# A change to a kernel

A Trainium2 kernel in raw Bass. Each change is traced through the code before it is run; then its result is given, and at the end why.

## The inputs

From the reference program:

~~~python
kernel_name = 'mk_vit_tower_d1_tok_img1024_r4_81ce07'
~~~

The reference program's inputs, by name, type and shape:

~~~text
x: float32 [8, 64, 64, 64]
L0_tok_w1: float32 [256, 1024]
L0_tok_b1: float32 [1024]
L0_tok_w2: float32 [1024, 256]
L0_tok_b2: float32 [256]
L0_tok_gamma: float32 [256]
L0_tok_beta: float32 [256]
L0_attn_in_proj_w: float32 [1288, 256]
L0_attn_conv_w: float32 [768, 1, 4]
L0_attn_conv_b: float32 [768]
L0_attn_norm_w: float32 [512]
L0_attn_out_proj_w: float32 [256, 512]
L0_attn_dt_bias: float32 [8]
L0_attn_A_log: float32 [8]
L0_attn_D_param: float32 [8]
L0_ffn_ln_gamma: float32 [256]
L0_ffn_ln_beta: float32 [256]
L0_ffn_fc1_q: int32 [256, 1024]
L0_ffn_fc1_scales: float32 [2, 1024]
L0_ffn_fc1_bias: float32 [1024]
L0_ffn_fc2_q: int32 [1024, 256]
L0_ffn_fc2_scales: float32 [8, 256]
L0_ffn_fc2_bias: float32 [256]
~~~

## The kernel

This version passes the check below. Parts that the changes do not touch are left out, as marked.

~~~python
from contextlib import ExitStack
import concourse.bass as bass
from concourse import mybir
ALU = mybir.AluOpType
ACT = mybir.ActivationFunctionType
F32 = mybir.dt.float32
F32R = mybir.dt.float32r
I32 = mybir.dt.int32
P = 128
EPS = 1e-5
class Count:
    def __init__(self, loop, per, extra):
# ... lines 13 to 30 left out
def at(value):
    return value.loop.register(value) if isinstance(value, Count) else value
def vit_tower(nc, x, tok_w1, tok_b1, tok_w2, tok_b2, tok_gamma, tok_beta, in_proj_w, conv_w, conv_b,
# ... lines 34 to 38 left out
    HID = tok_w1.shape[1]
    DM = tok_w2.shape[1]
    NH = dt_bias.shape[0]
    DI = out_proj_w.shape[1]
    HD = DI // NH
    NS = (conv_w.shape[0] - DI) // 2
    TAPS = conv_w.shape[2]
    HALO = TAPS - 1
    E_ALL = in_proj_w.shape[0]
    T = 2 * P
# ... lines 49 to 51 left out
    NT = HID // P
    KM = DM // P
    KI = DI // P
    NCV = conv_w.shape[0] // P
    RING = 4
    assert CIN * 4 == 2 * P and KM == 2 and NS == P and PER_B == 4 and fc1_q.shape[1] == HID
    ctx = ExitStack()
    with ctx:
        def sb(name, shape, dt=F32):
            return ctx.enter_context(nc.sbuf_tensor(name, shape, dt))
        def sem(name):
            return ctx.enter_context(nc.semaphore(name))
        w1 = [sb(f"w1_{p}", [P, KM, HID], F32R) for p in ("hi", "lo")]
        w2 = [sb(f"w2_{p}", [P, NT, DM], F32R) for p in ("hi", "lo")]
        win = [sb(f"win_{p}", [P, KM, E_ALL], F32R) for p in ("hi", "lo")]
        wout = [sb(f"wout_{p}", [P, KI, DM], F32R) for p in ("hi", "lo")]
        f1 = [sb(f"f1_{p}", [P, KM, HID], F32R) for p in ("hi", "lo")]
        f2 = [sb(f"f2_{p}", [P, NT, DM], F32R) for p in ("hi", "lo")]
        ident = sb("ident", [P, P])
# ... lines 71 to 73 left out
        b1c = sb("b1c", [P, NT])
        fcb = sb("fcb", [P, NT])
        fcb_raw = sb("fcb_raw", [P, NT])
        fcb_part = sb("fcb_part", [P, NT])
        cw = sb("cw", [P, NCV, TAPS])
        cb = sb("cb", [P, NCV])
        nw = sb("nw", [P, KI])
        lng = sb("lng", [P, KM])
        lnb = sb("lnb", [P, KM])
        gam = sb("gam", [P, DM])
        bet = sb("bet", [P, DM])
        b2r = sb("b2r", [P, DM])
        fb2 = sb("fb2", [P, DM])
        dpar = sb("dpar", [P, NH])
        dtb = sb("dtb", [P, 2, NH])
        alog = sb("alog", [P, 2, NH])
        expa = sb("expa", [P, 2, NH])
# ... lines 91 to 93 left out
        ffull = sb("ffull", [P, RING, T])
        hid = [sb(f"hid_{p}", [P, NT, T], F32R) for p in ("hi", "lo")]
        ytok = sb("ytok", [P, 2, DM])
        h1 = sb("h1", [P, 2, 2, DM])
        u = sb("u", [P, 2, DM])
        uT = [sb(f"uT_{p}", [P, KM, T], F32R) for p in ("hi", "lo")]
        raw = sb("raw", [P, NCV, HALO + T])
        acc = sb("acc", [P, 3, T])
        xc = sb("xc", [P, NCV, T])
        sz = sb("sz", [P, 2, DI])
# ... lines 104 to 117 left out
        dmat = sb("dmat", [P, NH, P])
        dlast = sb("dlast", [P, NH])
        S = sb("S", [P, DI])
        yb = sb("yb", [P, 2, DI])
# ... lines 122 to 127 left out
        res = sb("res", [P, 2, 2, DM])
        f = sb("f", [P, 2, DM])
        fT = [sb(f"fT_{p}", [P, KM, T], F32R) for p in ("hi", "lo")]
        ob = sb("ob", [P, 2, DM])
# ... lines 132 to 139 left out
        wide = [bank("wide0"), bank("wide1")]
        tmb = bank("tmb")
        trb = bank("trb")
        bcb = bank("bcb")
        yib = bank("yib")
        yxb = bank("yxb")
# ... lines 146 to 154 stand in the diff
        dequant = sem("dequant")
        w_turned = sem("w_turned")
        w_hi = sem("w_hi")
        w_lo = sem("w_lo")
        beta_product = sem("beta_product")
        fcb_ready = sem("fcb_ready")
# ... lines 161 to 175 left out
        halo_ready = sem("halo_ready")
# ... lines 177 to 260 left out
            return known(k, lambda i: i >= 1)
        def heads(ap):
# ... lines 263 to 276 stand in the diff
                return [[w[:, i, :] for w in w1]]
            if kind == "w2":
                return [[w[:, i * HALF:(i + 1) * HALF, :].rearrange("p k n -> p (k n)") for w in w2]]
            if kind == "win":
                e0, e1 = i * 4 * P, min((i + 1) * 4 * P, E_ALL)
                return [[w[:, k, e0:e1] for w in win] for k in range(KM)]
# ... lines 283 to 290 stand in the diff
            n_parts += len(parts(kind, i))
# ... lines 292 to 332 stand in the diff
        @block.sync
        def _(sp):
            def load_x(j, q):
                if not (isinstance(j, int) and j >= TILES):
                    wait(sp, xs_hi, j - 1)
                    wait(sp, xs_lo, j - 1)
                    if isinstance(j, int):
                        img = j // PER_B
                    else:
                        img = (j - q % PER_B) // PER_B
                    for a in range(2):
                        sp.dma_start(xin[q % 2][a * CIN:(a + 1) * CIN, :].rearrange("c (r w) -> c r w", w=WW),
                                     x_rows[a, img, q % PER_B]).then_inc(x_loaded[q % 2], 16)
# ... lines 346 to 351 stand in the diff
                    for a in range(2):
                        sp.dma_start(xin[q % 2][a * CIN:(a + 1) * CIN, :].rearrange("c (r w) -> c r w", w=WW),
                                     x_rows[a, bass.ds(k.loop.image + 2, 1), q][0]).then_inc(x_loaded[q % 2], 16)
                if has_prev(k):
                    for c in range(2):
                        g = 2 * (k - 1) + c
# ... lines 358 to 371 stand in the diff
                elif kind == "w2":
                    sp.dma_start(dst.rearrange("p (k n) -> p k n", n=DM),
                                 tok_w2[i * HALF * P:(i + 1) * HALF * P, :].rearrange("(k p) n -> p k n", p=P)).then_inc(s, 16)
                elif kind == "win":
                    rows = min(4 * P, E_ALL - i * 4 * P)
                    full = rows // P
                    sp.dma_start(dst[:, 0:full * DM].rearrange("p (k n) -> p k n", n=DM),
# ... lines 379 to 404 stand in the diff
        @block.gpsimd
        def _(pool):
            pool.memset(ident[:, :], 0.0).then_inc(ident_ready, 1)
            pool.memset(ident4[:, :, :], 0.0).then_inc(ident_ready, 1)
            pool.memset(notfirst[:, :], 1.0).then_inc(ident_ready, 1)
            pool.memset(zeros[:, :], 0.0).then_inc(ident_ready, 1)
            pool.memset(S[:, :], 0.0).then_inc(ident_ready, 1)
            pool.memset(mhalf[:, :], -0.5).then_inc(ident_ready, 1)
            pool.wait_ge(ident_ready, 6)
            pool.affine_select(out=ident[:, :], in_=ident[:, :], compare_op=ALU.not_equal, fill=1.0, base=0,
                               pattern=[[-1, P]], channel_multiplier=1).then_inc(ident_ready, 1)
            pool.affine_select(out=ident4[:, :, :], in_=ident4[:, :, :], compare_op=ALU.not_equal, fill=1.0,
                               base=0, pattern=[[0, 4], [-1, P]], channel_multiplier=1).then_inc(ident_ready, 1)
# ... lines 418 to 469 left out
            def residual(k, q, c):
# ... lines 471 to 473 left out
                pool.tensor_tensor(res[:, par, c, :], h2[:, c, :], x3[:, c, :], ALU.add).then_inc(res_steps, 1)
                pool.wait_ge(res_steps, at(2 * g + 1))
                pool.tensor_tensor(res[:, par, c, :], res[:, par, c, :], fb2[:, :], ALU.add).then_inc(res_steps, 1)
            def halo(j, q):
                wait(pool, taps, 3 * NCV * j)
                passed(pool)
                if q % PER_B == 0:
                    pool.memset(raw[:, :, 0:HALO], 0.0).then_inc(halo_ready, 1)
                else:
# ... lines 483 to 488 stand in the diff
                    decay_x(k, 0)
                    add_skip(k, 0)
# ... lines 491 to 506 left out
                if has_scan(k):
                    decay_x(k, 1)
                    skip_x(k, 1)
                    std_x3(k, 0)
# ... lines 511 to 538 stand in the diff
                wait(act, tok1_done, NT * j)
                act.activation(xs[0][:, :, :], xin[q % 2][:, :].rearrange("p (t b) -> p b t", b=2),
                               ACT.Copy).then_inc(xs_hi, 1)
            def x_and_b(k, c):
# ... lines 543 to 548 left out
                act.activation(btm[:, :], yib[:, 0:NS], ACT.Copy).then_inc(btm_done, 1)
# ... lines 550 to 555 left out
            def square(k, c):
# ... lines 557 to 560 left out
                act.activation(sq[:, :], yb[:, c, :], ACT.Square, accum_out=ssum[:, c:c + 1]).then_inc(sq_done, 1)
            def hidden(i, func, bias, done, full, full_done, hi_done, lo_done, hid_free, between):
                for n in range(NT + 1):
                    if n < NT:
                        act.wait_ge(done, at(NT * i + n + 1))
                        wait(act, lo_done, NT * i + n + 1 - RING)
                        act.activation(full[:, n % RING, :], wide[n % 2][:, 0:T], func,
                                       bias=bias[:, n:n + 1]).then_inc(full_done, 1)
                    if n >= 1:
                        if n == 1:
                            wait(act, *hid_free)
                        act.wait_ge(full_done, at(NT * i + n))
                        act.activation(hid[0][:, n - 1, :], full[:, (n - 1) % RING, :], ACT.Copy).then_inc(hi_done, 1)
                    between(n)
# ... lines 575 to 584 stand in the diff
                else:
                    for n in range(NT):
# ... lines 587 to 590 left out
                if has_prev(k):
                    act.wait_ge(fT_done, at(i + 1))
                    wait(act, fc1_done, NT * i)
                    act.activation(fT[0][:, :, :], yxb[:, :].rearrange("p (k t) -> p k t", t=T),
# ... lines 595 to 602 stand in the diff
                if has_next(k):
# ... lines 604 to 611 left out
                if has_next(k):
                    act.wait_ge(halo_ready, at(j + 1))
                    for n in range(NCV):
                        m = NCV * j + n
                        act.wait_ge(xbc_done, at(m + 1))
                        act.activation(raw[:, n, HALO:HALO + T], wide[n % 2][:, 0:T], ACT.Copy).then_inc(raw_done, 1)
                        wait(act, xc_done, m - 2)
                        act.activation(acc[:, n % 3, :], wide[n % 2][:, 0:T], ACT.Identity,
# ... lines 620 to 624 left out
                    for c in range(2):
                        act.wait_ge(z_done, at(2 * j + c + 1))
                        wait(act, gated, 2 * j - 1 + c)
                        act.activation(sz[:, c, :], wide[c][:, :], ACT.Silu).then_inc(sz_done, 1)
# ... lines 629 to 634 stand in the diff
                    act.activation(dex[:, :, :], dab[:, :, :], ACT.Exp, scale=-1.0).then_inc(dt_act, 1)
# ... lines 636 to 639 left out
                    act.activation(dec[:, :, :], da[:, :, :], ACT.Exp, scale=-1.0).then_inc(dt_act, 1)
                    act.preload_act_table_set("gelu_and_others")
            def conv_silu(k, j, n):
# ... lines 643 to 646 left out
                    wait(act, yinter_done, 2 * j)
# ... lines 648 to 653 stand in the diff
        def _(pe):
            def product(dst, pairs):
                n = len(pairs)
                for m, (lhs, rhs) in enumerate(pairs):
                    pe.matmul(dst, lhs[0], rhs[0], start=(m == 0), stop=False)
# ... lines 659 to 691 stand in the diff
                if c == 1:
# ... lines 693 to 699 left out
                for n in range(KI):
                    last = pe.transpose(trb[:, n * P:(n + 1) * P], xc[:, n, t], ident[:, :])
                last.then_inc(xT_done, 1)
                wait(pe, yb_done, g)
                pe.transpose(yib[:, 0:NS], xc[:, KI, t], ident[:, :]).then_inc(bT_done, 1)
# ... lines 705 to 709 left out
            def spread(k, q, c, half):
                g, par = 2 * k + c, q % 2
                wait(pe, scan_done, 2 * g + half)
                for h in range(4):
                    col = decz[:, par, c, half * 4 + h:half * 4 + h + 1]
                    last = pe.transpose(bcb[:, h * P:(h + 1) * P], col.to_broadcast([P, P]), ident[:, :])
                last.then_inc(bcast_done, 1)
            def scan_products(k, c):
# ... lines 718 to 726 left out
                for h in range(NH):
                    if h % 4 == 0:
                        pe.wait_ge(mask_done, at(2 * g + h // 4 + 1))
                    last = pe.matmul(yib[:, h * HD:(h + 1) * HD], dmat[:, h, :], xdt[:, h * HD:(h + 1) * HD],
# ... lines 731 to 737 left out
            def turn_y(k, c):
                g = 2 * k + c
                pe.wait_ge(gated, at(g + 1))
                for n in range(KI):
                    last = pe.transpose(trb[:, n * P:(n + 1) * P], yb[:, c, n * P:(n + 1) * P], ident[:, :])
# ... lines 743 to 761 left out
            def tok2(j, c):
                for m in range(NT):
                    pe.wait_ge(tok_lo, at(NT * j + m + 1))
                    last = product_part(tmb[:, 0:DM], hid, w2, m, c)
                last.then_inc(tok2_done, 1)
            def fc2(i, c):
                for m in range(NT):
                    pe.wait_ge(fc_lo, at(NT * i + m + 1))
                    last = product_part(tmb[:, 0:DM], hid, f2, m, c)
                last.then_inc(fc2_done, 1)
            def product_part(dst, lhs, rhs, m, c):
                for o, (a, b) in enumerate(((0, 0), (0, 1), (1, 0))):
                    last = pe.matmul(dst, lhs[a][:, m, c * P:(c + 1) * P], rhs[b][:, m, :],
                                     start=(m == 0 and o == 0), stop=(m == NT - 1 and o == 2))
                return last
            def turn_pair(dst, src):
                for n in range(KM):
                    for c in range(2):
                        last = pe.transpose(dst[:, n * T + c * P:n * T + (c + 1) * P], src[:, c, n * P:(n + 1) * P],
# ... lines 781 to 792 left out
            def step(k, q):
# ... lines 794 to 796 left out
                for n in range(NT):
                    if has_next(k):
                        if n >= 2:
                            pe.wait_ge(gelu_done, at(NT * j + n - 1))
                        else:
                            wait(pe, sz_done, 2 * j + n - 1)
                        product(wide[n % 2][:, 0:T], [([w[:, m, n * P:(n + 1) * P] for w in w1], [v[:, m, :] for v in xs])
                                                      for m in range(KM)]).then_inc(tok1_done, 1)
# ... lines 805 to 812 left out
                            turn_products(k)
# ... lines 814 to 823 stand in the diff
                if has_prev(k):
                    pe.wait_ge(ya_done, at(2 * k + 1) if has_scan(k) else 2 * TILES)
                    pe.wait_ge(f_done, at(2 * i + 2))
                    turn_pair(yxb, f).then_inc(fT_done, 1)
# ... lines 828 to 833 stand in the diff
                        pe.wait_ge(y_stats, at(10 * j + 6))
# ... lines 835 to 840 stand in the diff
                    if has_prev(k):
                        if n >= 2:
                            pe.wait_ge(silu_done, at(NT * i + n - 1))
                        elif has_next(k):
                            pe.wait_ge(gelu_done, at(NT * j + NT + n - 1))
                        elif has_scan(k):
                            pe.wait_ge(sz_done, 2 * k + n + 1)
                        else:
                            pe.wait_ge(silu_done, NT * i + n - 1)
                        product(wide[n % 2][:, 0:T], [([w[:, m, n * P:(n + 1) * P] for w in f1], [v[:, m, :] for v in fT])
# ... lines 851 to 856 stand in the diff
                    pe.wait_ge(u_done, at(2 * j + 2))
# ... lines 858 to 862 left out
                if has_prev(k):
                    if has_scan(k):
                        pe.wait_ge(h2_stats, at(8 * k + 1))
                    else:
# ... lines 867 to 872 stand in the diff
                    if has_next(k):
                        pe.wait_ge(uT_lo, at(j + 1))
                    else:
                        pe.wait_ge(xtm_done, 2 * k + 2)
# ... lines 877 to 882 stand in the diff
                                       [([v[:, m, c * P:(c + 1) * P] for v in uT], [w[:, m, E_ALL - NH:E_ALL] for w in win])
                                        for m in range(KM)])
                    last.then_inc(dt_done, 1)
# ... lines 886 to 893 left out
                if has_next(k):
                    for n in range(4, NCV):
                        channels(k, j, n)
                    for c in range(2):
                        pe.wait_ge(tap0_done, at(NCV * j + NCV + c - 1))
                        product(wide[c][:, :], [([v[:, m, c * P:(c + 1) * P] for v in uT], [w[:, m, 0:DI] for w in win])
                                                for m in range(KM)]).then_inc(z_done, 1)
                if has_prev(k):
                    if has_scan(k):
                        pe.wait_ge(h2_stats, at(8 * k + 5))
# ... lines 904 to 932 stand in the diff
                                  ALU.subtract).then_inc(lo_done, 1)
            def scan(k, c, half):
                g, hs = 2 * k + c, slice(4 * half, 4 * half + 4)
# ... lines 936 to 939 left out
                dve.tensor_tensor_scan(dmat[:, hs, :].rearrange("p h t -> p (h t)"), bcb[:, :],
                                       ident4[:, :, :].rearrange("p h t -> p (h t)"), 0.0,
                                       ALU.mult, ALU.add).then_inc(scan_done, 1)
            def keep_last(k, c, half):
                g, hs = 2 * k + c, slice(4 * half, 4 * half + 4)
# ... lines 945 to 1048 left out
            def step(k, q):
                j, i = k + 1, k - 1
                for n in range(NT):
# ... lines 1052 to 1055 left out
                    if has_scan(k):
# ... lines 1057 to 1067 left out
                            mask(k, 0, 1)
                        if n == 6:
# ... lines 1070 to 1075 stand in the diff
                    state(k, q, 0)
                if has_next(k):
# ... lines 1078 to 1083 stand in the diff
                if has_prev(k):
                    dve.wait_ge(fT_hi, at(i + 1))
                    dve.tensor_tensor(fT[1][:, :, :], yxb[:, :].rearrange("p (k t) -> p k t", t=T), fT[0][:, :, :],
                                      ALU.subtract).then_inc(fT_lo, 1)
                if has_next(k):
                    make_h1(j, q + 1, 0)
# ... lines 1090 to 1095 stand in the diff
                if has_next(k):
                    make_h1(j, q + 1, 1)
# ... lines 1098 to 1100 left out
                rows = []
                if has_next(k):
                    rows.append(rows_h1(j, q + 1, 1))
# ... lines 1104 to 1109 stand in the diff
                    if has_prev(k):
                        hidden_lo(i, n, ffull, fc_hi, fc_lo)
                    if has_next(k) and n in (1, 4):
                        norm_u(j, q + 1, n // 4)
                    if has_scan(k) and n == 2:
                        scan(k, 1, 1)
# ... lines 1116 to 1121 stand in the diff
                if has_scan(k):
                    own_part(k, 1)
# ... lines 1124 to 1157 left out
            def convolve(j, n):
                seq = 3 * (NCV * j + n)
                for t in range(1, TAPS):
                    for m in (n, n + 1):
# ... lines 1162 to 1167 left out
                        dve.scalar_tensor_tensor(out=acc[:, m % 3, :], in0=raw[:, m, o:o + T],
                                                 scalar=cw[:, m, HALO - t:HALO - t + 1], in1=acc[:, m % 3, :],
                                                 op0=ALU.mult, op1=ALU.add).then_inc(taps, 1)
            def step_bias(j):
                dve.wait_ge(dt_done, at(j + 1))
                dve.tensor_tensor(dtr[:, :, :], bcb[:, 0:2 * NH].rearrange("p (c h) -> p c h", c=2), dtb[:, :, :],
                                  ALU.add).then_inc(dt_vec, 1)
            def time_steps(j, q):
                par = q % 2
                dve.wait_ge(dt_vec, at(4 * j + 1))
# ... lines 1178 to 1183 stand in the diff
                dve.tensor_scalar(decz[:, par, :, :], dec[:, :, :], notfirst[:, 0:1], None,
                                  ALU.mult).then_inc(dt_vec, 1)
            def multiply_up(k):
                dve.wait_ge(decT_done, at(k + 1))
                dve.tensor_tensor_scan(pT[:, :], tmb[0:2 * NH, 0:P], zeros[0:2 * NH, :], 1.0, ALU.mult,
                                       ALU.add).then_inc(pT_done, 1)
            def keep_products(k, q):
# ... lines 1191 to 1196 stand in the diff
        'L0_attn_dt_bias', 'L0_attn_A_log', 'L0_attn_D_param', 'L0_ffn_ln_gamma', 'L0_ffn_ln_beta',
        'L0_ffn_fc1_q', 'L0_ffn_fc1_scales', 'L0_ffn_fc1_bias', 'L0_ffn_fc2_q', 'L0_ffn_fc2_scales',
        'L0_ffn_fc2_bias']
_OUTS = [((8, 1024, 256), 'float32')]
def kernel(**inputs):
# ... lines 1202 to 1207 left out
    for name in _INS:
        a = _np.ascontiguousarray(inputs[name])
        arrays[f"in_{name}_dram"] = a
        args.append(nc.dram_tensor(f"in_{name}_dram", a.shape, _mybir.dt.from_np(a.dtype), kind="ExternalInput").ap())
    for i, (shape, dtype) in enumerate(_OUTS):
        dt = _mybir.dt.from_np(_np.dtype(dtype))
        args.append(nc.dram_tensor(f"out_{i}_dram", shape, dt, kind="ExternalOutput").ap())
# ... lines 1215 to 1218 left out
~~~

## The check

Each version is built for the chip and then run in the instruction-level simulator with its race detector on. The run must end, and the outputs must be finite and agree with the reference within bounds. A version can fail by a data race, a semaphore race, a deadlock, NaN or inf, wrong values, a read of memory that it has not written, or a refusal by the build. The simulator fills memory that was never written with NaN and refuses most reads of bytes that still belong to an earlier tile.

## Change 1, to the kernel above

~~~diff
--- before.py
+++ after.py
@@ -146,9 +146,11 @@
         dsb = bank("dsb")
         waits_passed = sem("waits_passed")
         x_loaded = [sem("x_loaded0"), sem("x_loaded1")]
+        tok_const_loaded = sem("tok_const_loaded")
         const_loaded = sem("const_loaded")
-        w_loaded = [sem("w_loaded0"), sem("w_loaded1")]
-        scale_loaded = [sem("scale_loaded0"), sem("scale_loaded1")]
+        w_loaded = [sem(f"w_loaded{n}") for n in range(8)]
+        fc_loaded = [sem(f"fc_loaded{n}") for n in range(3)]
+        scale_loaded = [sem(f"scale_loaded{n}") for n in range(3)]
         ident_ready = sem("ident_ready")
         const_ready = sem("const_ready")
         expa_ready = sem("expa_ready")
@@ -263,14 +265,11 @@
             return ap.rearrange("p (h d) -> p h d", h=NH)
         def per_head(ap):
             return ap.unsqueeze(2).to_broadcast([P, NH, HD])
-        stage = [dmat[:, :, :].rearrange("p h t -> p (h t)"), yb[:, :, :].rearrange("p c n -> p (c n)")]
-        scale_stage = [h1[:, :, :, :].rearrange("p a c n -> p (a c n)"),
-                       res[:, :, :, :].rearrange("p a c n -> p (a c n)")]
         W1ROWS = tok_w1.rearrange("(c a b) n -> a c b n", a=2, b=2)
         LOADS = []
         LOADS += [("w1", k) for k in range(KM)] + [("w2", k) for k in range(2)]
         LOADS += [("win", k) for k in range(3)] + [("wout", 0)]
-        LOADS += [("f1", k) for k in range(KM)] + [("f2", k) for k in range(2)]
+        LOADS += [("f1", k) for k in range(4)] + [("f2", k) for k in range(4)]
         HALF = NT // 2
         def parts(kind, i):
             if kind == "w1":
@@ -283,8 +282,8 @@
             if kind == "wout":
                 return [[w[:, k, :] for w in wout] for k in range(KI)]
             if kind == "f1":
-                return [[w[:, i, :] for w in f1]]
-            return [[w[:, i * HALF:(i + 1) * HALF, :].rearrange("p k n -> p (k n)") for w in f2]]
+                return [[w[:, i // 2, (i % 2) * 4 * P:(i % 2 + 1) * 4 * P] for w in f1]]
+            return [[w[:, 2 * i:2 * i + 2, :].rearrange("p k n -> p (k n)") for w in f2]]
         FIRST_PART, n_parts = [], 0
         for kind, i in LOADS:
             FIRST_PART.append(n_parts)
@@ -292,41 +291,57 @@
         FIRST_PART.append(n_parts)
         IN_FC = [n for n, (kind, _) in enumerate(LOADS) if kind in ("f1", "f2")]
         TURNED = [n for n, (kind, _) in enumerate(LOADS) if kind in ("win", "wout")]
+        flat2, flat3 = "p a b -> p (a b)", "p a b c -> p (a b c)"
+        stage = [raw[:, :, :].rearrange(flat2)[:, 0:HID], h1[:, :, :, :].rearrange(flat3),
+                 ffull[:, :, :].rearrange(flat2), res[:, :, :, :].rearrange(flat3),
+                 dmat[:, :, :].rearrange(flat2), yb[:, :, :].rearrange(flat2),
+                 xc[:, 0:3, :].rearrange(flat2), sz[:, :, :].rearrange(flat2)]
+        FC_SLOTS = 3
+        for n in range(len(IN_FC)):
+            stage.append([stage[2][:, 0:2 * DM], stage[2][:, 2 * DM:4 * DM],
+                          f[:, :, :].rearrange(flat2)][n % FC_SLOTS])
+        scale_stage = [stage[3][:, 0:2 * DM], stage[3][:, 2 * DM:4 * DM], ob[:, :, :].rearrange(flat2)]
+        turn_banks = [[yxb, yib], [bcb, dsb]]
         def part_source(n, p):
             kind, i = LOADS[n]
-            if kind == "win":
-                width = min(4 * P, E_ALL - i * 4 * P)
-                return wide[p][:, 0:width]
-            if kind == "wout":
-                return wide[p % 2][:, (p // 2) * DM:(p // 2 + 1) * DM]
-            return stage[n % 2]
+            if n in TURNED:
+                banks = turn_banks[TURNED.index(n) % 2]
+                if kind == "win":
+                    return banks[p][:, 0:min(4 * P, E_ALL - i * 4 * P)]
+                return banks[p % 2][:, (p // 2) * DM:(p // 2 + 1) * DM]
+            return stage[n]
         def load_count(n):
-            return 16 * sum(2 if LOADS[m][0] == "w1" or LOADS[m] == ("win", 2) else 1 for m in range(n % 2, n + 1, 2))
+            if n in IN_FC:
+                o = IN_FC.index(n)
+                return fc_loaded[o % FC_SLOTS], 16 * (o // FC_SLOTS + 1)
+            return w_loaded[n], 32 if LOADS[n][0] == "w1" or LOADS[n] == ("win", 2) else 16
         def part_scale(n, p):
             kind, i = LOADS[n]
             if kind == "wout":
                 return nw[:, p:p + 1]
             if kind == "f1":
-                return lng[:, i:i + 1]
+                return lng[:, i // 2:i // 2 + 1]
             return 0.5 if kind == "f2" else 1.0
         block = ctx.enter_context(nc.Block())
+        TOK_CONSTS = [
+            (b1c[:, :], tok_b1.rearrange("(n p) -> p n", p=P)),
+            (b2r[:, :], tok_b2.partition_broadcast(P)),
+            (gam[:, :], tok_gamma.partition_broadcast(P)),
+            (bet[:, :], tok_beta.partition_broadcast(P)),
+        ]
         CONSTS = [
-            (b1c[:, :], tok_b1.rearrange("(n p) -> p n", p=P)),
-            (fcb_raw[:, :], fc1_bias.rearrange("(n p) -> p n", p=P)),
             (cw[:, :, :], conv_w.rearrange("(n p) o k -> p n (o k)", p=P)),
             (cb[:, :], conv_b.rearrange("(n p) -> p n", p=P)),
-            (nw[:, :], norm_w.rearrange("(n p) -> p n", p=P)),
-            (lng[:, :], ln_gamma.rearrange("(n p) -> p n", p=P)),
-            (lnb[:, :], ln_beta.rearrange("(n p) -> p n", p=P)),
-            (gam[:, :], tok_gamma.partition_broadcast(P)),
-            (bet[:, :], tok_beta.partition_broadcast(P)),
-            (b2r[:, :], tok_b2.partition_broadcast(P)),
-            (fb2[:, :], fc2_bias.partition_broadcast(P)),
-            (dpar[:, :], D_param.partition_broadcast(P)),
             (dtb[:, 0, :], dt_bias.partition_broadcast(P)),
             (dtb[:, 1, :], dt_bias.partition_broadcast(P)),
             (alog[:, 0, :], A_log.partition_broadcast(P)),
             (alog[:, 1, :], A_log.partition_broadcast(P)),
+            (nw[:, :], norm_w.rearrange("(n p) -> p n", p=P)),
+            (dpar[:, :], D_param.partition_broadcast(P)),
+            (lng[:, :], ln_gamma.rearrange("(n p) -> p n", p=P)),
+            (lnb[:, :], ln_beta.rearrange("(n p) -> p n", p=P)),
+            (fcb_raw[:, :], fc1_bias.rearrange("(n p) -> p n", p=P)),
+            (fb2[:, :], fc2_bias.partition_broadcast(P)),
         ]
         x_rows = x.rearrange("i c (t r a) w -> a i t c r w", a=2, r=ROWS)
         out_rows = out.rearrange("i (t p) n -> (i t) p n", p=P)
@@ -346,6 +361,9 @@
             def step(k, q):
                 if isinstance(k, int):
                     load_x(k + 4, q)
+                    if k == 0:
+                        for o in range(FC_SLOTS, len(IN_FC)):
+                            load_fc(o)
                 else:
                     wait(sp, xs_hi, k + 3)
                     wait(sp, xs_lo, k + 3)
@@ -358,14 +376,26 @@
                         sp.wait_ge(out_ready, at(g + 1))
                         dst = out_rows[g] if isinstance(k, int) else out_rows[bass.ds(g.loop.image * g.per + g.extra, 1)][0]
                         sp.dma_start(dst, ob[:, c, :]).then_inc(out_stored[c], 16)
-            for j in range(2):
-                load_x(j, j)
-            for n, (kind, i) in enumerate(LOADS):
-                if n >= 2:
-                    sp.wait_ge(w_lo, at(FIRST_PART[n - 1]))
-                if n - 2 in IN_FC and LOADS[n - 2][0] == "f1":
-                    sp.wait_ge(beta_product, at(IN_FC.index(n - 2) + 1))
-                dst, s = stage[n % 2], w_loaded[n % 2]
+            def load_fc(o):
+                n, slot = IN_FC[o], o % FC_SLOTS
+                kind, i = LOADS[n]
+                if o >= FC_SLOTS:
+                    sp.wait_ge(w_lo, FIRST_PART[n - FC_SLOTS + 1])
+                    if o - FC_SLOTS < 4:
+                        sp.wait_ge(beta_product, o - FC_SLOTS + 1)
+                dst, s, sdst = stage[n].bitcast(I32), fc_loaded[slot], scale_stage[slot]
+                if kind == "f1":
+                    rows, cols = slice((i // 2) * P, (i // 2 + 1) * P), slice((i % 2) * 4 * P, (i % 2 + 1) * 4 * P)
+                    sp.dma_start(dst, fc1_q[rows, cols]).then_inc(s, 16)
+                    sp.dma_start(sdst, fc1_scales[i // 2][cols].partition_broadcast(P)).then_inc(scale_loaded[slot], 16)
+                else:
+                    sp.dma_start(dst.rearrange("p (k n) -> p k n", n=DM),
+                                 fc2_q[2 * i * P:2 * (i + 1) * P, :].rearrange("(k p) n -> p k n", p=P)).then_inc(s, 16)
+                    sp.dma_start(sdst.rearrange("p (k n) -> p k n", n=DM),
+                                 fc2_scales[2 * i:2 * (i + 1), :].partition_broadcast(P)).then_inc(scale_loaded[slot], 16)
+            load_x(0, 0)
+            for n, (kind, i) in enumerate(LOADS[:IN_FC[0]]):
+                dst, s = stage[n], w_loaded[n]
                 if kind == "w1":
                     for a in range(2):
                         sp.dma_start(dst[a * CIN:(a + 1) * CIN, :], W1ROWS[a, :, i, :]).then_inc(s, 16)
@@ -379,26 +409,21 @@
                                  in_proj_w[i * 4 * P:(i * 4 + full) * P, :].rearrange("(k p) n -> p k n", p=P)).then_inc(s, 16)
                     if rows % P:
                         sp.dma_start(dst[0:NH, full * DM:(full + 1) * DM], in_proj_w[E_ALL - NH:E_ALL, :]).then_inc(s, 16)
-                elif kind == "wout":
+                else:
                     sp.dma_start(dst.rearrange("p (k n) -> p k n", n=DI),
                                  out_proj_w.rearrange("(k p) n -> p k n", p=P)).then_inc(s, 16)
-                else:
-                    o = IN_FC.index(n)
-                    if o >= 2:
-                        sp.wait_ge(dequant, at(o - 1))
-                    sdst = scale_stage[o % 2]
-                    if kind == "f1":
-                        sp.dma_start(dst.bitcast(I32), fc1_q[i * P:(i + 1) * P, :]).then_inc(s, 16)
-                        sp.dma_start(sdst, fc1_scales[i].partition_broadcast(P)).then_inc(scale_loaded[o % 2], 16)
-                    else:
-                        sp.dma_start(dst.bitcast(I32).rearrange("p (k n) -> p k n", n=DM),
-                                     fc2_q[i * HALF * P:(i + 1) * HALF * P, :].rearrange("(k p) n -> p k n", p=P)).then_inc(s, 16)
-                        sp.dma_start(sdst.rearrange("p (k n) -> p k n", n=DM),
-                                     fc2_scales[i * HALF:(i + 1) * HALF, :].partition_broadcast(P)).then_inc(scale_loaded[o % 2], 16)
-                if n == 0:
+                if n == 3:
+                    for dst, src in TOK_CONSTS:
+                        sp.dma_start(dst, src, allow_slow_non_contiguous=True).then_inc(tok_const_loaded, 16)
+                if n == 6:
                     for dst, src in CONSTS:
                         sp.dma_start(dst, src, allow_slow_non_contiguous=True).then_inc(const_loaded, 16)
+                if n == 7:
+                    load_x(1, 1)
             load_x(2, 2)
+            sp.wait_ge(w_lo, FIRST_PART[4])
+            for o in range(FC_SLOTS):
+                load_fc(o)
             steps(sp, step)
             for c in range(2):
                 sp.wait_ge(out_stored[c], at(16 * TILES))
@@ -483,6 +508,8 @@
                     pool.tensor_copy(raw[:, :, 0:HALO], raw[:, :, T:T + HALO]).then_inc(halo_ready, 1)
             def step(k, q):
                 j = k + 1
+                if k == 0:
+                    pool.wait_ge(const_loaded, 16 * len(CONSTS))
                 if has_scan(k):
                     scale_x(k, q, 0)
                     skip_x(k, 0)
@@ -511,28 +538,28 @@
                     add_skip(k, 1)
                     decay_state(k, q, 1)
                     inverse_rms(k, 1)
+                    if k == 0:
+                        pool.wait_ge(dequant, len(IN_FC))
+                        pool.wait_ge(const_ready, 1)
                     residual(k, q, 0)
                     std_h2(k, 1)
                     std_x3(k, 1)
                     residual(k, q, 1)
             split_x(0, 0)
-            pool.wait_ge(const_ready, at(1))
-            pool.wait_ge(dequant, at(len(IN_FC)))
             steps(pool, step)
         @block.scalar
         def _(act):
-            act.wait_ge(const_loaded, at(16 * len(CONSTS)))
-            act.activation(expa[:, :, :], alog[:, :, :], ACT.Exp).then_inc(expa_ready, 1)
-            for n, (kind, i) in enumerate(LOADS):
+            def split_load(n):
+                kind, i = LOADS[n]
                 for p, (hi, lo) in enumerate(parts(kind, i)):
                     if n in TURNED:
-                        act.wait_ge(w_turned, at(TURNED.index(n) + 1))
-                        if p >= 2:
-                            act.wait_ge(w_lo, FIRST_PART[n] + p - 1)
+                        act.wait_ge(w_turned, TURNED.index(n) + 1)
                     elif n in IN_FC:
-                        act.wait_ge(dequant, at(IN_FC.index(n) + 1))
+                        act.wait_ge(dequant, IN_FC.index(n) + 1)
                     else:
-                        act.wait_ge(w_loaded[n % 2], at(load_count(n)))
+                        act.wait_ge(*load_count(n))
+                    if kind == "wout" and p >= 2:
+                        act.wait_ge(w_lo, FIRST_PART[n] + p - 1)
                     act.activation(hi, part_source(n, p), ACT.Copy, scale=part_scale(n, p)).then_inc(w_hi, 1)
             def split_x(j, q):
                 act.wait_ge(x_loaded[q % 2], at(32 * count_pairs(j, q)))
@@ -575,10 +602,14 @@
             def step(k, q):
                 j, i = k + 1, k - 1
                 def in_tok1(n):
+                    if k == -1 and n in (3, 6):
+                        split_load(1 + n // 3)
                     if has_scan(k) and n == 1:
                         x_and_b(k, 0)
                     if n == NT - 1:
                         act.preload_act_table_set("silu_and_others")
+                if k == -1:
+                    act.wait_ge(tok_const_loaded, 16 * len(TOK_CONSTS))
                 if has_next(k):
                     hidden(j, ACT.Gelu, b1c, tok1_done, hfull, gelu_done, tok_hi, tok_lo,
                            (fc2_done, 2 * (j - 2)), in_tok1)
@@ -595,8 +626,16 @@
                                    ACT.Copy).then_inc(fT_hi, 1)
                 if has_scan(k):
                     x_and_b(k, 1)
+                if k == -1:
+                    for n in TURNED:
+                        if n == TURNED[-1]:
+                            act.wait_ge(const_loaded, 16 * len(CONSTS))
+                        split_load(n)
                 if known(k, lambda i: i + 2 < TILES):
                     split_x(k + 2, q + 2)
+                if k == 0:
+                    for n in IN_FC:
+                        split_load(n)
                 if has_prev(k):
                     hidden(i, ACT.Silu, fcb, fc1_done, ffull, silu_done, fc_hi, fc_lo,
                            (tok2_done, 2 * j + 2) if has_next(k) else (fc2_done, 2 * i), lambda n: None)
@@ -629,6 +668,8 @@
                     for n in range(NCV - 2, NCV):
                         conv_silu(k, j, n)
                     act.preload_act_table_set("natural_log_exp_and_others")
+                    if k == -1:
+                        act.activation(expa[:, :, :], alog[:, :, :], ACT.Exp).then_inc(expa_ready, 1)
                     act.wait_ge(dt_vec, at(4 * j + 1))
                     act.activation(dab[:, :, :], dtr[:, :, :], ACT.Abs).then_inc(dt_act, 1)
                     act.wait_ge(dt_act, at(4 * j + 1))
@@ -648,6 +689,8 @@
                 act.activation(xc[:, n, :], acc[:, n % 3, :], ACT.Silu).then_inc(xc_done, 1)
             def count_pairs(j, q):
                 return j // 2 + 1 if isinstance(j, int) else Count(j.loop, j.per // 2, j.extra // 2 + 1)
+            split_load(0)
+            split_load(1)
             split_x(0, 0)
             steps(act, step)
         @block.tensor
@@ -659,33 +702,36 @@
                     pe.matmul(dst, lhs[0], rhs[1], start=False, stop=False)
                     last = pe.matmul(dst, lhs[1], rhs[0], start=False, stop=(m == n - 1))
                 return last
-            pe.wait_ge(ident_ready, 9)
-            for n, (kind, i) in enumerate(LOADS):
-                if n in TURNED:
-                    pe.wait_ge(w_loaded[n % 2], at(load_count(n)))
-                    if TURNED.index(n):
-                        pe.wait_ge(w_lo, at(FIRST_PART[n]))
-                    if kind == "win":
-                        rows = min(4 * P, E_ALL - i * 4 * P)
-                        src = stage[n % 2].rearrange("p (k n) -> p k n", n=DM)
-                        for kt in range(KM):
-                            for t in range(0, rows, P):
-                                h = min(P, rows - t)
-                                last = pe.transpose(wide[kt][:, t:t + h], src[0:h, t // P, kt * P:(kt + 1) * P],
-                                                    ident[0:h, 0:h])
-                    else:
-                        src = stage[n % 2].rearrange("p (k n) -> p k n", n=DI)
-                        for kt in range(KI):
-                            for t in range(KM):
-                                o = (kt // 2) * DM + t * P
-                                last = pe.transpose(wide[kt % 2][:, o:o + P], src[:, t, kt * P:(kt + 1) * P],
-                                                    ident[:, :])
-                    last.then_inc(w_turned, 1)
-                elif kind == "f1":
-                    pe.wait_ge(dequant, at(IN_FC.index(n) + 1))
-                    for t in range(NT):
-                        last = pe.matmul(tmb[:, i * NT + t:i * NT + t + 1], stage[n % 2][:, t * P:(t + 1) * P],
-                                         lnb[:, i:i + 1], start=True, stop=True)
+            def turn_load(n):
+                kind, i = LOADS[n]
+                banks = turn_banks[TURNED.index(n) % 2]
+                pe.wait_ge(*load_count(n))
+                if TURNED.index(n) >= 2:
+                    pe.wait_ge(w_lo, FIRST_PART[n - 1])
+                if kind == "win":
+                    rows = min(4 * P, E_ALL - i * 4 * P)
+                    src = stage[n].rearrange("p (k n) -> p k n", n=DM)
+                    for kt in range(KM):
+                        for t in range(0, rows, P):
+                            h = min(P, rows - t)
+                            last = pe.transpose(banks[kt][:, t:t + h], src[0:h, t // P, kt * P:(kt + 1) * P],
+                                                ident[0:h, 0:h])
+                else:
+                    src = stage[n].rearrange("p (k n) -> p k n", n=DI)
+                    for kt in range(KI):
+                        for t in range(KM):
+                            o = (kt // 2) * DM + t * P
+                            last = pe.transpose(banks[kt % 2][:, o:o + P], src[:, t, kt * P:(kt + 1) * P],
+                                                ident[:, :])
+                last.then_inc(w_turned, 1)
+            def beta_share():
+                pe.wait_ge(const_loaded, 16 * len(CONSTS))
+                for i in range(4):
+                    pe.wait_ge(dequant, i + 1)
+                    for t in range(4):
+                        o = (i // 2) * NT + (i % 2) * 4 + t
+                        last = pe.matmul(yxb[:, o:o + 1], stage[IN_FC[i]][:, t * P:(t + 1) * P],
+                                         lnb[:, i // 2:i // 2 + 1], start=True, stop=True)
                     last.then_inc(beta_product, 1)
             def prepare(k, q, c):
                 g, par, t = 2 * k + c, q % 2, slice(c * P, (c + 1) * P)
@@ -814,10 +860,15 @@
                 if has_scan(k):
                     scan_products(k, 0)
                     state_product(k, 0)
+                if k == -1:
+                    turn_load(TURNED[0])
+                    pe.wait_ge(w_lo, FIRST_PART[4])
                 if has_next(k):
                     if has_scan(k):
                         pe.wait_ge(pp_done, at(k + 1))
                     tok2(j, 0)
+                if k == -1:
+                    turn_load(TURNED[1])
                 if has_scan(k):
                     pe.wait_ge(xtm_done, at(2 * k + 1))
                     turn_y(k, 0)
@@ -828,6 +879,9 @@
                 if has_next(k):
                     pe.wait_ge(y_stats, at(10 * j + 1))
                     tok2(j, 1)
+                if k == -1:
+                    turn_load(TURNED[2])
+                    turn_load(TURNED[3])
                 if has_scan(k):
                     prepare(k, q, 1)
                     if has_next(k):
@@ -835,6 +889,8 @@
                     else:
                         pe.wait_ge(pp_done, k + 1)
                     out_proj(k, 0)
+                if k == 1:
+                    pe.wait_ge(w_lo, FIRST_PART[-1])
                 if has_prev(k):
                     pe.wait_ge(fT_lo, at(i + 1))
                 for n in range(NT):
@@ -851,6 +907,9 @@
                                                       for m in range(KM)]).then_inc(fc1_done, 1)
                     if has_scan(k) and n == 2:
                         spread(k, q, 1, 1)
+                if k == 0:
+                    beta_share()
+                    pe.wait_ge(fcb_ready, 2)
                 if has_scan(k):
                     scan_products(k, 1)
                 if has_next(k):
@@ -867,6 +926,8 @@
                         pe.wait_ge(out_ready, 2 * i)
                     fc2(i, 0)
                 if has_next(k):
+                    if k == -1:
+                        pe.wait_ge(w_lo, FIRST_PART[7])
                     pe.wait_ge(uT_lo, at(j + 1))
                     channels(k, j, 0)
                 if has_scan(k):
@@ -877,6 +938,8 @@
                     turn_y(k, 1)
                 if has_next(k):
                     channels(k, j, 1)
+                    if k == -1:
+                        pe.wait_ge(w_lo, FIRST_PART[8])
                     wait(pe, scan_done, 4 * j)
                     for c in range(2):
                         last = product(bcb[:, c * NH:(c + 1) * NH],
@@ -904,29 +967,28 @@
                     else:
                         pe.wait_ge(out_ready, 2 * i + 1)
                     fc2(i, 1)
-            pe.wait_ge(w_lo, at(FIRST_PART[-1]))
-            pe.wait_ge(fcb_ready, at(2))
+            pe.wait_ge(ident_ready, 9)
+            pe.wait_ge(w_lo, FIRST_PART[2])
             steps(pe, step)
         @block.vector
         def _(dve):
-            dve.wait_ge(const_loaded, at(16 * len(CONSTS)))
-            dve.tensor_scalar(fb2[:, :], fb2[:, :], 0.5, None, ALU.mult).then_inc(const_ready, 1)
-            dve.wait_ge(expa_ready, at(1))
-            for n, (kind, i) in enumerate(LOADS):
-                if n in IN_FC:
-                    o = IN_FC.index(n)
-                    dve.wait_ge(w_loaded[n % 2], at(load_count(n)))
-                    dve.wait_ge(scale_loaded[o % 2], 16 * (o // 2 + 1))
-                    dve.scalar_tensor_tensor(out=stage[n % 2], in0=stage[n % 2].bitcast(I32), scalar=-128.0,
-                                             in1=scale_stage[o % 2], op0=ALU.add, op1=ALU.mult).then_inc(dequant, 1)
+            def dequantise(n):
+                o = IN_FC.index(n)
+                dve.wait_ge(*load_count(n))
+                dve.wait_ge(scale_loaded[o % FC_SLOTS], 16 * (o // FC_SLOTS + 1))
+                dve.scalar_tensor_tensor(out=stage[n], in0=stage[n].bitcast(I32), scalar=-128.0,
+                                         in1=scale_stage[o % FC_SLOTS], op0=ALU.add, op1=ALU.mult).then_inc(dequant, 1)
+            def split_load(n):
+                kind, i = LOADS[n]
                 for p, (hi, lo) in enumerate(parts(kind, i)):
-                    dve.wait_ge(w_hi, at(FIRST_PART[n] + p + 1))
+                    dve.wait_ge(w_hi, FIRST_PART[n] + p + 1)
                     dve.scalar_tensor_tensor(out=lo, in0=part_source(n, p), scalar=part_scale(n, p), in1=hi,
                                              op0=ALU.mult, op1=ALU.subtract).then_inc(w_lo, 1)
-            dve.wait_ge(beta_product, at(KM))
-            dve.tensor_tensor(fcb_part[:, :], fcb_raw[:, :], tmb[:, 0:NT], ALU.add).then_inc(fcb_ready, 1)
-            dve.wait_ge(fcb_ready, at(1))
-            dve.tensor_tensor(fcb[:, :], fcb_part[:, :], tmb[:, NT:2 * NT], ALU.add).then_inc(fcb_ready, 1)
+            def fc1_bias_sum():
+                dve.wait_ge(beta_product, 4)
+                dve.tensor_tensor(fcb_part[:, :], fcb_raw[:, :], yxb[:, 0:NT], ALU.add).then_inc(fcb_ready, 1)
+                dve.wait_ge(fcb_ready, 1)
+                dve.tensor_tensor(fcb[:, :], fcb_part[:, :], yxb[:, NT:2 * NT], ALU.add).then_inc(fcb_ready, 1)
             def hidden_lo(j, n, full, hi_done, lo_done):
                 dve.wait_ge(hi_done, at(NT * j + n + 1))
                 dve.tensor_tensor(hid[1][:, n, :], full[:, n % RING, :], hid[0][:, n, :],
@@ -1070,6 +1132,11 @@
                             keep_products(k, q)
                     if has_prev(k) and n == 3:
                         norm_f(i, 1)
+                    if k == -1 and n in (3, 6):
+                        split_load(1 + n // 3)
+                if k == -1:
+                    split_load(TURNED[0])
+                    dve.wait_ge(tok_const_loaded, 16 * len(TOK_CONSTS))
                 if has_scan(k):
                     own_part(k, 0)
                     gate(k, 0)
@@ -1078,6 +1145,8 @@
                     make_y(j, 0)
                     moments(rows_y(j, 0))
                     centre_y(j, 0)
+                if k == -1:
+                    split_load(TURNED[1])
                 if has_scan(k):
                     mean_square(k, 0)
                     y_lo(k, 0)
@@ -1090,6 +1159,8 @@
                     make_y(j, 1)
                     moments(rows_h1(j, q + 1, 0), rows_y(j, 1))
                     centre_y(j, 1)
+                if k == -1:
+                    split_load(TURNED[2])
                 if has_scan(k):
                     scan(k, 1, 0)
                     keep_last(k, 1, 0)
@@ -1104,6 +1175,12 @@
                 if has_scan(k):
                     rows.append(rows_h2(k, 0))
                 moments(*rows)
+                if k == -1:
+                    dve.wait_ge(const_loaded, 16 * len(CONSTS))
+                    split_load(TURNED[3])
+                if k == 0:
+                    dve.tensor_scalar(fb2[:, :], fb2[:, :], 0.5, None, ALU.mult).then_inc(const_ready, 1)
+                    dequantise(IN_FC[0])
                 for n in range(NT):
                     if has_scan(k) and n == NT - 1:
                         from_state(k, q, 1)
@@ -1116,6 +1193,12 @@
                         keep_last(k, 1, 1)
                     if has_scan(k) and n == 3:
                         mask(k, 1, 1)
+                    if k == 0 and n == 4:
+                        for m in IN_FC:
+                            if m + 1 in IN_FC:
+                                dequantise(m + 1)
+                            split_load(m)
+                        fc1_bias_sum()
                     if has_scan(k) and n == 5:
                         make_x3(k, 0)
                         moments(rows_x3(k, 0))
@@ -1178,6 +1261,8 @@
                 dve.wait_ge(dt_act, at(4 * j + 3))
                 dve.scalar_tensor_tensor(out=dtt[:, par, :, :], in0=dtr[:, :, :], scalar=0.0, in1=dln[:, :, :],
                                          op0=ALU.max, op1=ALU.add).then_inc(dt_vec, 1)
+                if j == 0:
+                    dve.wait_ge(expa_ready, 1)
                 dve.wait_ge(dt_vec, at(4 * j + 2))
                 dve.tensor_tensor(da[:, :, :], dtt[:, par, :, :], expa[:, :, :], ALU.mult).then_inc(dt_vec, 1)
                 dve.wait_ge(dt_act, at(4 * j + 4))
@@ -1191,6 +1276,8 @@
                 dve.wait_ge(ppT_done, at(k + 1))
                 dve.tensor_copy(pp[:, q % 2, :, :, :].rearrange("p a c h -> p (a c h)"),
                                 tmb[:, P:P + 4 * NH]).then_inc(pp_done, 1)
+            split_load(0)
+            split_load(1)
             steps(dve, step)
 _INS = ['x', 'L0_tok_w1', 'L0_tok_b1', 'L0_tok_w2', 'L0_tok_b2', 'L0_tok_gamma', 'L0_tok_beta',
         'L0_attn_in_proj_w', 'L0_attn_conv_w', 'L0_attn_conv_b', 'L0_attn_norm_w', 'L0_attn_out_proj_w',
~~~

### Trace

1. Hunks in order.
   - Semaphores: eight `w_loaded`, three `fc_loaded`, three `scale_loaded`, and `tok_const_loaded`.
   - `LOADS`: f1 and f2 become four quarter loads each.
   - Staging: `stage` and `scale_stage` become views of `raw`, `h1`, `ffull`, `res`, `dmat`, `yb`, `xc`, `sz`, `f`, `ob`. `turn_banks` uses yxb/yib and bcb/dsb instead of the wide banks. Constants split into two lists.
   - SP: loads issue early, `load_fc` runs over three slots, and loads 3 to 7 go in step 0.
   - Pool: waits move into step 0.
   - ACT: `split_load` and the `expa` Exp move into steps -1 and 0.
   - PE: `turn_load` in step -1, `beta_share` in step 0 using yxb, new `w_lo` waits.
   - DVE: `dequantise`, `split_load` and `fc1_bias_sum` in steps.

2. Numbers. KM=2, DM=256, NT=8 (HID=1024), KI=4, NH=8, NCV=6, E_ALL=1288. Loads: w1 are 0,1; w2 are 2,3; win are 4,5,6 (two parts each); wout is 7 (four parts); f1 are 8..11; f2 are 12..15. `FIRST_PART` is 0,1,2,3,4,6,8,10,14,15,...,22. So index 2 gives 2, index 4 gives 4, index 7 gives 10, index 8 gives 14, and the last gives 22.

3. Shapes. `raw` flat is 6*259=1554, cut to 1024. `h1`, `ffull`, `res`, `dmat`, `yb` and `sz` give 1024 each. `xc[:, 0:3, :]` gives 768; load 6 has 264 rows, two full blocks to 512 and eight rows in 512:768, so it fits. FC slots are 512 wide: f1 quarters `4 * P` = 512, f2 two rows of 256. `f` and `ob` are 512. The f1 target `w[:, i // 2, (i % 2) * 4 * P:...]` matches `fc1_q[rows, cols]` and `lng[:, i // 2:...]`. All fit.

4. Can a DMA count be met early? Loads 0, 1 and 6 issue two DMAs and wait for 32, the total. Each `fc_loaded` slot gets its next DMA only after `sp.wait_ge(w_lo, FIRST_PART[n - FC_SLOTS + 1])`: for o=3, n=11, that is w_lo 15, so load 8 is consumed. Constants wait for the full list. No partial count is used.

5. Step -1, turning. PE turns 4 into yxb/yib and 5 into bcb/dsb. Turning 6 waits w_lo FIRST_PART[5]=6, so load 4 is read out; turning 7 waits 8, so load 5 is read out. wout has parts 0,2 in bcb and 1,3 in dsb. ACT on part 2 waits w_lo 11, so DVE has left part 0; part 3 waits 12. DVE on a part waits its `w_hi`. The Trainium skill makes any two engines on one bank and quadrant a collision, reads included, and these waits keep ACT and DVE in different banks. The dt product uses bcb after `pe.wait_ge(w_lo, FIRST_PART[8])` = 14. Closed.

6. Step -1, cycle? ACT at n=3 splits load 2, then at loop n=4 gives tok_hi 4; DVE n=3 does hidden_lo(3), then load 2's low part. PE: tok1, turn 4, w_lo 4, tok2(0,0), turn 5, tok2(0,1) after y_stats 1, turn 6, turn 7. DVE: load 4, make_y 0, load 5, make_y 1, load 6, moments, load 7. Turn 7 needs DVE's load 5, which needs only w_turned 2 through ACT. make_y 1 needs tok2_done 2, issued before turn 6. No cycle.

7. Who overwrites the staging views? `xc` and `sz` are written by ACT after its own w_turned waits. `dmat` and `yb` are touched in step 0, after w_lo. `h1` is written by DVE after its own low split and after its wait for `y_stats` 5, which a later DVE instruction gives, and ACT's read precedes the split through w_hi. `ffull` and `res` are reloaded after SP's `wait_ge(w_lo, FIRST_PART[4])`. Pool's `residual` writes `res` only after `dequant` reaches 8. ACT first writes `ffull` as a hidden buffer in step 1, after fc1_done, which follows `pe.wait_ge(w_lo, FIRST_PART[-1])`. Closed for these.

8. `raw` has another writer: `pool.memset(raw[:, :, 0:HALO], 0.0)`. Could it land before DVE's load 0 low split reads `raw`? Pool's `split_x(0, 0)` is tied to ACT's xs_hi, after ACT's reads; DVE's read is ordered through w_lo, via PE's `wait_ge(w_lo, FIRST_PART[2])`. Any Pool wait on tok1_done or y_stats ahead of halo would order it. The halo call and what precedes it are in omitted lines. No printed line shows a violation; this stays open.

9. Step 0, quarter loads. DVE dequantises 8 before the loop; at n=4 it runs dequantise(m+1), split_load(m). For m=10, dequantise(11) needs `load_fc(3)`: w_lo 15 (given at m=8) and beta_product 1. PE reaches `beta_share` after spread at n=2, which needs scan_done 3 from DVE's scan(0,1,0), before this loop. Share i needs dequant i+1, and load o=4 needs beta 2 and w_lo 16. The chain goes forward; for o=7 only w_lo FIRST_PART[13]=19 is needed, met at m=12, ahead of dequantise(15) at m=14.

10. Does SP reach load_fc(3)? It first runs load_x(4), waiting for xs_hi 3 and xs_lo 3. ACT's split_x(2) precedes its FC splits. Pool's printed tail, from `decay_x(k, 1)` to the last `residual`, holds no split, so Pool's split_x(2) sits earlier, ahead of std_x3(0,0) (which needs DVE n=5) and ahead of the `dequant` wait. No cycle there. `norm_u` at n=4 needs Pool's statistics; the visible Pool tail does not contain them either, so they too come earlier.

11. ACT now blocks in step 0 where `hidden(i, ACT.Silu...)` stands in later steps. There DVE's `hidden_lo(i, n, ...)` in the same loop already depends on that place, so work DVE needs before the loop must precede it. The insertion has the same dependency shape.

12. yxb in `beta_share`. Earlier y in yxb must be read out: PE's turn_y(0,0) waits gated 1, a DVE step after the chunk's y is formed, and precedes `beta_share` on PE. The matmuls write columns 0..15 with start and stop each, so cleared bits harm no sum. DVE reads after beta 4; PE then waits fcb_ready 2 before scan_products(0,1) can write yxb. ACT reads fcb in step 1 behind fc1_done, after that PE wait.

13. Constants. `b1c` is guarded on ACT, and `b2r`, `gam`, `bet` on DVE, by tok_const_loaded. `cw`, `cb`, `nw`, `lng` follow ACT's or DVE's const_loaded waits in step -1. `lnb` has PE's wait; `dpar` has Pool's step 0 wait. `expa` runs after ACT's const wait, and DVE waits `expa_ready` at j=0. `fb2` is halved after DVE's const wait, and Pool waits const_ready before residual.

14. Step tests `k == -1`, `k == 0`, `k == 1` need plain integers. The looped loader uses `image + 2` for tile k+4, which puts the first looped k at 4, so these steps are unrolled. Operands: PE reads F32 stages from SBUF, Pool touches no PSUM, and DVE's dequantise has two SBUF inputs at partition 0.

15. Weighing. No certain fault emerges. The riskiest printed new access is yxb in `beta_share`, closed by gated before it and `pe.wait_ge(fcb_ready, 2)` after it. The remaining doubt is the halo memset of `raw`, whose place is not printed; if unordered it would be a data race. The forecast is a pass.

Verdict before the run: it passes the check (chance of passing: 75 in 100).

### Result

The version failed with a data race.

~~~text
RaceCondition: Single-core race (core 0)
WRITE(raw) without proper synchronization with prior op READ(raw) which is DVE instruction #1, but this WRITE is only synchronized with DVE instructions through #0.
Prior Instruction I-10749 : DVE TensorScalarPtr wait:S[w_hi]>=1 out=[dt.float32r@w1_lo_set:[[2048, 128], [1, 1024]]] in=[dt.float32@raw_set:[[1554, 128], [1, 1024]], 1, dt.float32r@w1_hi_set:[[2048, 128], [1, 1024]]] op0=AluOpType.mult reverse0=False op1=AluOpType.subtract reverse1=False apply_transpose=False is_tensor_scalar_addr=False is_scalar_tensor_tensor=True is_tensor_tensor_scan=False negate_second_output=False  update:S[w_lo]++1
Current Instruction I-341 :  PL Memset out=[dt.float32@raw_set:[[1554, 128], [259, 6], [1, 3]]] mode=Const constant=0  update:S[halo_ready]++1
~~~

## Trying a fix

Step 8 found this fault: I-341 is Pool's memset of `raw`, and I-10749, DVE instruction #1, is load 0's low split. Pool is ordered only through DVE #0. The halo of tile 0 must wait for `w_lo` 1; `passed(pool)` should follow that wait.

~~~diff
--- before.py
+++ after.py
@@ -501,4 +501,6 @@
                 pool.tensor_tensor(res[:, par, c, :], res[:, par, c, :], fb2[:, :], ALU.add).then_inc(res_steps, 1)
             def halo(j, q):
+                if j == 0:
+                    pool.wait_ge(w_lo, 1)
                 wait(pool, taps, 3 * NCV * j)
                 passed(pool)
~~~

DVE gives `w_lo` 1 with the very read that races, and that read waits for ACT's `w_hi` 1, so both reads of `raw` precede the memset. DVE's first split needs nothing from Pool's halo, so no cycle arises, and later increments come from the same engine in order. ACT's writes of `raw` wait for `halo_ready`. The other staging views look guarded; a second hidden race in a left-out line is the main risk. Chance of passing: 83 in 100.

The patched version passed the check.

The run confirms that a Pool wait for `w_lo` 1 ahead of tile 0's memset cures the race; the patched version was not run on a chip. It gives up only overlap of that memset with load 0's split and keeps all of the change. The same wait just before `steps(pool, step)` would also serve. The body of `passed` is left out, so the need to precede it is a guess that no run tested.

## Why change 1 failed

The deciding rule is from the Trainium skill's architecture page: engines run in parallel and only semaphores order them. Before the change `raw` staged nothing, so its first write needed no wait for a load.

A chip could be harmed: a memset that lands between ACT's read and DVE's would make the low parts 0 - hi in the columns that it zeroes, cancelling those weights. Not run on a chip.

The trace in hindsight. Step 8 found the exact pair and then left it open. Step 15 weighed that doubt as a pass, on the chance that some Pool wait stood ahead of halo.

The printed code already leaned the other way. The halo's own `wait(pool, taps, 3 * NCV * j)` asks for 0 at j=0. The diff removes `pool.wait_ge(dequant, at(len(IN_FC)))` from before `steps(pool, step)`. `split_x(0, 0)` on ACT is issued after ACT's reads of the staging, but DVE's low split follows separately, and no printed Pool line waits for `w_lo`. Those facts made the unordered write the likelier reading.

In the run of the patched version the check found no second fault behind this one.

To carry over. When a change stages loads in a buffer that already has an owner, evaluate the owner's first write at trip 0 and require that it is ordered after every engine that reads the staged data, the last reader included.
